# A change to a kernel

A Trainium2 kernel in raw Bass for eight cores. Each change is traced through the code before it is run; then its result is given, and at the end why.

## The inputs

From the reference program:

~~~python
kernel_name = 'mk_prb_d1_jaxref_1024_361a39'
def setup_inputs(seed: int = 0):
    np.random.seed(seed)
    _w = jnp.asarray
    def _L0_attn_setup():
        import jax, jax.numpy as jnp
        import numpy as np
        D_MODEL = 1024
        D_STATE = 128
        BATCH = 8
        SEQ = 4096
        key = jax.random.key(seed)
        ks = jax.random.split(key, 10)
        s = 0.1
        return {'x': jax.random.normal(ks[0], (BATCH, SEQ, D_MODEL), dtype=jnp.float32), 'Wi': jax.random.normal(ks[1], (D_STATE, D_MODEL), dtype=jnp.float32) * 0.02, 'bi': jnp.zeros((D_STATE,), dtype=jnp.float32), 'Ws': jax.random.normal(ks[2], (D_STATE, D_MODEL), dtype=jnp.float32) * 0.02, 'bs': jnp.zeros((D_STATE,), dtype=jnp.float32), 'Wo': jax.random.normal(ks[3], (D_MODEL, D_STATE), dtype=jnp.float32) * 0.02, 'bo': jnp.zeros((D_MODEL,), dtype=jnp.float32), 'A': jax.random.normal(ks[4], (D_STATE, D_STATE), dtype=jnp.float32) * s, 'B': jax.random.normal(ks[5], (D_STATE, D_STATE), dtype=jnp.float32) * s, 'C': jax.random.normal(ks[6], (D_STATE, D_STATE), dtype=jnp.float32) * s}
    _L0_attn_in = _L0_attn_setup()
    def _L0_ffn_setup():
        import jax, jax.numpy as jnp
        import numpy as np
        B, S, H, E, I, K = (2, 2048, 1024, 8, 1024, 2)
        ALPHA, LIMIT = (1.702, 7.0)
        key = jax.random.key(seed)
        ks = jax.random.split(key, 5)
        sc = 0.02
        return {'hidden_states': jax.random.normal(ks[0], (B, S, H), jnp.float32), 'router_weight': jax.random.normal(ks[1], (H, E), jnp.float32) * sc, 'gate_up_proj': jax.random.normal(ks[2], (E, H, 2 * I), jnp.float32) * sc, 'gate_up_proj_bias': jnp.zeros((E, 2 * I), jnp.float32), 'down_proj': jax.random.normal(ks[3], (E, I, H), jnp.float32) * sc, 'down_proj_bias': jnp.zeros((E, H), jnp.float32)}
    _L0_ffn_in = _L0_ffn_setup()
    _d = {
        "L0_attn_x": _L0_attn_in["x"],
        "L0_attn_Wi": _L0_attn_in["Wi"],
        "L0_attn_bi": _L0_attn_in["bi"],
        "L0_attn_Ws": _L0_attn_in["Ws"],
        "L0_attn_bs": _L0_attn_in["bs"],
        "L0_attn_Wo": _L0_attn_in["Wo"],
        "L0_attn_bo": _L0_attn_in["bo"],
        "L0_attn_A": _L0_attn_in["A"],
        "L0_attn_B": _L0_attn_in["B"],
        "L0_attn_C": _L0_attn_in["C"],
        "L0_ffn_router_weight": _L0_ffn_in["router_weight"],
        "L0_ffn_gate_up_proj": _L0_ffn_in["gate_up_proj"],
        "L0_ffn_gate_up_proj_bias": _L0_ffn_in["gate_up_proj_bias"],
        "L0_ffn_down_proj": _L0_ffn_in["down_proj"],
        "L0_ffn_down_proj_bias": _L0_ffn_in["down_proj_bias"],
    }
    _x0 = _d["L0_attn_x"]
    _d["L0_attn_x"] = jax.random.normal(jax.random.fold_in(jax.random.key(seed), 1), (2, 8192, 1024), dtype=_x0.dtype)
    del _x0
    return _d
~~~

## The kernel

This version passes the check below. Parts that the changes do not touch are left out, as marked.

~~~python
import numpy as np
import concourse.bass as bass
import concourse.mybir as mybir
from contextlib import ExitStack
from concourse.bass_utils import run_bass_kernel_spmd
F32 = mybir.dt.float32
BF16 = mybir.dt.bfloat16
I32 = mybir.dt.int32
U32 = mybir.dt.uint32
AX = mybir.AxisListType.X
ALU = mybir.AluOpType
ACT = mybir.ActivationFunctionType
DM = 1024
NTOK = 2048
W = 128
LCH = 32
NCH = NTOK // LCH
WCH = 96
WOFF = W - WCH
NSTEP = WCH + LCH
TW = W + NTOK
NDC = DM // 128
NT = NTOK // 128
# ... lines 24 to 28 left out
NB = 39
GR = 3
NG = NB // GR
NR = 3
GUS = 2 * NI * NDC
GH = GUS // 2
# ... lines 35 to 44 stand in the diff
        self.engine = engine
        self.values = {}
    def inc(self, ins, sem):
        self.values[sem.name] = self.values.get(sem.name, 0) + 1
        ins.then_inc(sem, 1)
        return sem, self.values[sem.name]
    def after(self, mark):
        self.engine.wait_ge(mark[0], mark[1])
def build_nc():
    nc = bass.Bass("TRN2", target_bir_lowering=False)
    def din(name, shape):
        return nc.dram_tensor(name, shape, F32, kind="ExternalInput").ap()
    d_xm = din("xm", [NTOK, DM])
    d_xw = din("xw", [W, DM])
    d_dmask = din("dmask", [128, 1])
    d_eye = din("eye", [128, 128])
    d_AT = din("AT", [128, 128])
    d_BT = din("BT", [128, 128])
    d_CT = din("CT", [128, 128])
    d_WiT = din("WiT", [128, NDC, 128])
    d_WsT = din("WsT", [128, NDC, 128])
    d_WoT = din("WoT", [128, DM])
    d_Wr = din("Wr", [128, NDC, 8])
    d_bi = din("bi", [128, 1])
    d_bs = din("bs", [128, 1])
# ... lines 70 to 81 stand in the diff
    wgu_at = -(-nc.sbuf_base // 32) * 32
    wd_at = wgu_at + 2 * NR * GUS
    with ExitStack() as es:
        def sb(name, shape, dt):
            return es.enter_context(nc.sbuf_tensor(name, shape, dt))
        def ps(name, shape, dt):
            return es.enter_context(nc.psum_tensor(name, shape, dt))
        def sem(name):
            return es.enter_context(nc.semaphore(name))
        wgu = sb("wgu", [128, NR * GUS], BF16)
        wd = sb("wd", [128, NR * DNS], BF16)
        xg = sb("xg", [128, GR, DM], BF16)
        mix = sb("mix", [128, 13 * 512], BF16)
        actT = sb("actT", [128, GR, DM], BF16)
        zbuf = sb("zbuf", [128, 3, DM], BF16)
        SPb = sb("SPb", [128, 1 + TW], BF16)
        Dt = sb("Dt", [128, TW + LCH], BF16)
        G = sb("G", [128, NTOK], BF16)
# ... lines 100 to 104 left out
        sI16 = sb("sI16", [128, 128], BF16)
        sI32 = sb("sI32", [128, 128], F32)
        sWoT = sb("sWoT", [128, DM], BF16)
        sWr = sb("sWr", [128, NDC, 8], BF16)
        sbi = sb("sbi", [128, 1], F32)
        sbs = sb("sbs", [128, 1], F32)
        brow = sb("brow", [56, 2 * NI], BF16)
        sdm = sb("sdm", [128, 1], F32)
# ... lines 113 to 119 stand in the diff
        epst = sb("epst", [128, 1], F32)
        ohm = sb("ohm", [128, NT, 8], BF16)
# ... lines 122 to 128 stand in the diff
        lx0 = sb("lx0", [128, NG, NR], U32)
        lx1 = sb("lx1", [128, NG, NR], U32)
        lxd = sb("lxd", [128, NG, NR], U32)
        pgu = [ps("pg0", [128, 512], F32), ps("pu0", [128, 512], F32),
               ps("pg1", [128, 512], F32), ps("pu1", [128, 512], F32)]
        py = [ps("py0", [128, 512], F32), ps("py1", [128, 512], F32)]
        ptr = ps("ptr", [128, 1024], BF16)
        pch = ps("pch", [128, 512], F32)
# ... lines 137 to 141 left out
        tmpi = wd[:, 2 * DNS + TW:3 * DNS].bitcast(I32)
        def tm(lo, shape, of=tmp):
            n = 1
            for k in shape:
                n *= k
            names = "abc"[:len(shape)]
            flat = of[:, lo:lo + n]
            if len(shape) == 1:
                return flat
            return flat.rearrange("p (%s) -> p %s" % (" ".join(names), " ".join(names)),
                                  **{x: k for x, k in zip(names, shape)})
        r8 = [tm(128 * i, [NT, 8]) for i in range(3)]
        oh = tm(384, [2, NT, 8])
        smask = tm(640, [8, NT])
        m12 = tm(768, [4, NT])
        wk = tm(832, [2, NT])
        slot = tm(864, [2, NT])
        slotp = tm(896, [2, NT])
        sloti = tm(928, [2, NT], tmpi)
# ... lines 161 to 166 stand in the diff
        gexp = tm(2144, [NG, 9])
        gev = tm(2272, [NG, 9])
        lis = tm(2400, [NG, NR])
        bsrc = tm(2144, [136])
        brest = tm(2304, [136])
# ... lines 172 to 174 left out
        xT = mix[:, 3584:3584 + GR * DM].rearrange("p (i f) -> p i f", f=DM)
        ohp = mix[:, 0:4096].rearrange("p (k t f) -> p k t f", k=2, f=128)
        eqb = mix[:, 4096:4096 + 32 * NB].rearrange("p (i b) -> p i b", b=NB)
        rmap = wgu[:, GUS:GUS + 32 * NB * 4].rearrange("p (i b v) -> p i b v", b=NB, v=4)
        sWiT = actT[:, 0].rearrange("p (d f) -> p d f", f=128)
        sWsT = actT[:, 1].rearrange("p (d f) -> p d f", f=128)
        sdbo = brow[0:11, 0:DM]
        sgub = brow[32:56, :]
        ys_bf = SPb[:, 0:NTOK]
        w11 = Dt[0:11, 0:NTOK]
        pxt = [ptr[:], py[1][:].bitcast(BF16)]
        plog = pgu[3][:, 0:128].rearrange("p (t e) -> p t e", e=8)
        prank = py[0][:, 0:128].rearrange("p (t e) -> p t e", e=8)
        ptot = py[0][:, 128:256].rearrange("p (t e) -> p t e", e=8)
        pmap = pgu[2][:, 0:NB * 4].rearrange("p (b v) -> p b v", v=4)
        def XN(t):
            return xg[:, 0] if t == NT else wgu[:, t * DM:(t + 1) * DM]
        def XR(t):
            at = (t // 4) * GUS + (t % 4) * 2 * DM if t < 12 else GH + (t - 12) * 2 * DM
            return wgu[:, at:at + 2 * DM].bitcast(F32)
# ... lines 195 to 200 stand in the diff
        s_wr = sem("s_wr")
        s_proj = sem("s_proj")
        s_const = sem("s_const")
        s_late = sem("s_late")
        s_x = [sem("s_x%d" % i) for i in range(NT + 1)]
# ... lines 206 to 216 left out
        s_z = [sem("s_z%d" % i) for i in range(3)]
        s_zr = [sem("s_zr%d" % i) for i in range(8)]
        s_y = sem("s_y")
# ... lines 220 to 225 left out
        s_map = sem("s_map")
        s_gu = sem("s_gu")
        s_ta = sem("s_ta")
        s_dn = sem("s_dn")
        s_tx = sem("s_tx")
# ... lines 231 to 236 stand in the diff
        s_u = sem("s_u")
        s_sp = sem("s_sp")
        s_sigw = sem("s_sigw")
        s_ae = sem("s_ae")
        s_sig = sem("s_sig")
        s_yev = sem("s_yev")
        s_step = sem("s_step")
        s_w11 = sem("s_w11")
        s_ys = sem("s_ys")
        s_v = sem("s_v")
# ... lines 247 to 254 left out
        s_idx = sem("s_idx")
        s_tab = sem("s_tab")
        s_lx = sem("s_lx")
        s_wtm = sem("s_wtm")
        s_gate = sem("s_gate")
        s_up = sem("s_up")
        s_tw = sem("s_tw")
# ... lines 262 to 267 stand in the diff
        XND = 16 * NT // 2
# ... lines 269 to 275 stand in the diff
            for dst, src in [(sWiT, d_WiT), (sWsT, d_WsT), (sbi[:], d_bi), (sbs[:], d_bs)]:
                g.dma_start(dst, src).then_inc(s_proj, 16)
            for dst, src in [(sAT[:], d_AT), (sBT[:], d_BT), (sCT[:], d_CT), (sdm[:], d_dmask),
                             (stri[:], d_tri), (rc[:], d_rc), (sI32[:], d_eye)]:
                g.dma_start(dst, src).then_inc(s_const, 16)
            g.wait_ge(s_x[NT], 16)
            g.dma_start(wd[:, 0:DNS], d_Wd[0:128, :]).then_inc(s_wd, 16)
            g.dma_start(sWoT[:], d_WoT).then_inc(s_late, 16)
            g.dma_start(brow[0:8, 0:DM], d_dbr).then_inc(s_late, 16)
            g.wait_ge(s_xnd[0], XND)
            g.wait_ge(s_xt, NT // 2)
            g.dma_start(wgu[:, 0:GH], d_W0[0:128, :]).then_inc(s_w0, 16)
            g.wait_ge(s_xnd[1], XND)
            g.wait_ge(s_xt, NT)
# ... lines 290 to 296 stand in the diff
                g.indirect_dma_start(out=xg[:, j % GR], out_offset=None, in_=d_xn,
                                     in_offset=bass.IndirectOffsetOnAxis(ap=gidx[:, j:j + 1], axis=0),
                                     bounds_check=last_token, oob_is_err=True).then_inc(s_xg[j % GR], 16)
            def load(dst, src, index, k, arrived):
                for place in range(1 if k == 0 else 0, NR):
                    g.indirect_dma_start(out=dst(place), out_offset=None, in_=src,
                                         in_offset=bass.IndirectOffsetOnAxis(ap=index[:, k, place:place + 1], axis=0),
                                         bounds_check=last_weight, oob_is_err=False).then_inc(arrived, 16)
            def load0(k):
# ... lines 306 to 308 left out
                else:
                    g.wait_ge(s_gu, 6 * k - 3)
                load(lambda p: wgu[:, p * GUS:p * GUS + GH], d_W0, lx0, k, s_l0)
            def load1(k):
                if k > 0:
                    g.wait_ge(s_gu, 6 * k)
# ... lines 315 to 321 left out
                load(lambda p: wd[:, p * DNS:(p + 1) * DNS], d_Wd, lxd, k, s_ld)
            gather(0)
            load0(0)
            gather(1)
# ... lines 326 to 347 stand in the diff
            for t in range(NT):
                s.dma_start(X(t), d_xm[t * 128:(t + 1) * 128, :]).then_inc(s_x[t], 16)
            s.dma_start(X(NT), d_xw[:, :]).then_inc(s_x[NT], 16)
            s.wait_ge(s_split, 3)
            for k in range(3):
                s.dma_start(d_gub[k], bpart[:, k, 0:128]).then_inc(s_bout, 16)
                s.dma_start(d_bo[k], bpart[:, k, 128:136]).then_inc(s_bout, 16)
# ... lines 355 to 377 stand in the diff
            def load_offset(name, table, top):
                reg = t.alloc_register(name)
                t.reg_load(reg, table)
                return reg, t.snap(reg, donate=True, min_val=0, max_val=2 * top,
                                   guaranteed_mod_val=0, out_of_modulus=1024)
            def ring_matmul(out, lhs, tile, at, value, o, start, stop):
                rhs = tile[:, bass.ds((value + 2 * o) // 2, 512)]
                ins = t.matmul(out, lhs, rhs, start=start, stop=stop, skip_group_check=True)
                t.free_register(lowered.lower(rhs.offset * 2 + at))
                return ins
            def x_transposes(tc):
# ... lines 389 to 393 left out
                for dc in range(NDC):
                    ins = t.transpose(pxt[tc % 2][:, dc * 128:(dc + 1) * 128],
                                      XN(tc)[:, dc * 128:(dc + 1) * 128], sI16[:])
                ins.then_inc(s_xt, 1)
            def logits(tc):
# ... lines 399 to 401 left out
                for dc in range(NDC):
                    ins = t.matmul(plog[:, tc, :], xfm[:, tc % 8, dc, :], sWr[:, dc, :],
                                   start=(dc == 0), stop=(dc == NDC - 1), skip_group_check=True)
                ins.then_inc(s_log, 1)
            def u_and_sp(q):
# ... lines 407 to 414 left out
                for dc in range(NDC):
                    ins = t.matmul(pgu[0][:, 0:n], sWiT[:, dc, :], xfm[:, c0:c0 + nt, dc, :],
                                   start=(dc == 0), stop=(dc == NDC - 1))
# ... lines 418 to 420 left out
                for dc in range(NDC):
                    ins = t.matmul(pgu[1][:, 0:n], sWsT[:, dc, :], xfm[:, c0:c0 + nt, dc, :],
                                   start=(dc == 0), stop=(dc == NDC - 1))
                ins.then_inc(s_ms, 1)
            def D_rows(q):
                n = 512 if q < 4 else 128
                c0 = W + 512 * q if q < 4 else 0
                bank = pgu[2 - 2 * (q % 2)]
# ... lines 429 to 433 left out
                elif q >= 2:
                    t.wait_ge(s_D, q - 1)
                t.matmul(bank[:, 0:n], sAT[:], SPb[:, c0:c0 + n],
                         start=True, stop=False, skip_group_check=True)
                t.matmul(bank[:, 0:n], sBT[:], u_bf[:, c0:c0 + n],
                         start=False, stop=True, skip_group_check=True).then_inc(s_md, 1)
# ... lines 440 to 449 left out
            def chain(n):
                if n == 0:
                    t.wait_ge(s_D, 5)
                else:
                    t.wait_ge(s_step, n)
                if n % 8 == 0:
                    b0 = WOFF + n
                    inj = Dt[:, b0:b0 + NTOK].rearrange("p (c l) -> p l c", l=LCH)[:, 0:8, :]
                    t.matmul(pch[:].rearrange("p (l c) -> p l c", c=NCH), sI16[:], inj,
                             start=True, stop=False, skip_group_check=True)
                if n == 0:
                    rhs = gz[:]
                elif n <= WCH:
                    rhs = gw[:, ((n - 1) % 2) * NCH:((n - 1) % 2) * NCH + NCH]
                else:
                    rhs = G[:, n - 1 - WCH:NTOK:LCH]
                t.matmul(pch[:, (n % 8) * NCH:(n % 8 + 1) * NCH], sAT[:], rhs,
                         start=False, stop=True, skip_group_check=True).then_inc(s_mstep, 1)
            for n in range(PRE[0]):
                chain(n)
            t.wait_ge(s_cnt, 1)
            t.matmul(py[0][:, 128:256], ones[:], ohm[:].rearrange("p t e -> p (t e)"),
                     start=True, stop=True, skip_group_check=True)
            t.matmul(py[0][:, 0:128], stri[:, 0], ohm[:].rearrange("p t e -> p (t e)"),
                     start=True, stop=True, skip_group_check=True).then_inc(s_rank, 1)
            for n in range(PRE[0], PRE[0] + PRE[1]):
                chain(n)
            for i in range(2 * NT):
                if i % NT == 0:
                    t.wait_ge(s_ohp, 2 + 2 * (i // NT))
                ins = t.matmul(pgu[2][:, 0:NB * 4], ohp[:, i // NT, i % NT, :],
# ... lines 481 to 483 left out
            def bank_free(k, turn):
                if turn > 0 and TURNS[turn - 1] >= 6 and k == NG - 1:
# ... lines 486 to 488 left out
                elif TURNS[turn - 1] < 6:
# ... lines 490 to 492 left out
            def x_group(k, i):
# ... lines 494 to 496 left out
                elif i == 0:
# ... lines 498 to 500 left out
                for q in range(NDC):
                    ins = t.transpose(ptr[:, q * 128:(q + 1) * 128], xg[:, i, q * 128:(q + 1) * 128], sI16[:])
                ins.then_inc(s_tx, 1)
            def act_group(k, u):
                bank_free(k, TURNS.index(u))
                t.wait_ge(s_act, 6 * k + u + 1)
                for q in range(4):
# ... lines 508 to 519 stand in the diff
                    else:
# ... lines 521 to 528 stand in the diff
                    else:
                        t.wait_ge(s_w11, q)
# ... lines 531 to 554 stand in the diff
                h, i = divmod(u, GR)
                j = GR * k + i
                n = 6 * k + u
                if i == 0:
# ... lines 559 to 567 left out
                pg, pu = pgu[2 * (n % 2)], pgu[2 * (n % 2) + 1]
                oe = ohe[32:56, j:j + 1].to_broadcast([24, 128])
                t.matmul(pg[:], oe, sgub[:, h * 512:(h + 1) * 512],
                         start=True, stop=False, skip_group_check=True)
                t.matmul(pu[:], oe, sgub[:, NI + h * 512:NI + (h + 1) * 512],
                         start=True, stop=False, skip_group_check=True)
                for dc in range(NDC):
                    o = h * GH + dc * 1024
                    lhs = xT[:, i, dc * 128:(dc + 1) * 128]
                    ring_matmul(pg[:], lhs, wgu, wgu_at, at, o, False, dc == NDC - 1)
                    ins = ring_matmul(pu[:], lhs, wgu, wgu_at, at, o + 512, False, dc == NDC - 1)
# ... lines 579 to 587 stand in the diff
                unit = 6 + i
                if i == 0:
                    if k == 0:
                        t.wait_ge(s_wd, 16)
                    t.wait_ge(s_ld, 16 * (2 + NR * k))
                reg, at = load_offset("dn%d" % j, rgt[0:1, 1, j:j + 1], (NR - 1) * DNS)
                for n in range(2):
                    if j > 0:
                        t.wait_ge(s_yev, 2 * j - 1 + n)
                    for ic in range(NDC):
                        if n == 0 and ic % 4 == 0:
                            t.wait_ge(s_ae, 6 * k + i + 1 + 3 * (ic // 4))
                        ins = ring_matmul(py[n][:], actT[:, i, ic * 128:(ic + 1) * 128], wd, wd_at, at,
# ... lines 601 to 608 stand in the diff
                        x_group(k + 1, i)
                t.free_register(reg)
            for n in range(PRE[0] + PRE[1], NPRE):
                chain(n)
            t.wait_ge(s_tab, 3)
            t.wait_ge(s_bias, 32)
            for i in range(GR):
                x_group(0, i)
            for k in range(NG):
                for u in range(6):
# ... lines 619 to 624 stand in the diff
        def _(v):
            c = Count(v)
            v.memset(gz[:], 0.0).then_inc(s_init, 1)
            v.memset(epst[:], EPS).then_inc(s_init, 1)
# ... lines 629 to 636 left out
            def moments(tc):
                b = tc % 2
                v.wait_ge(s_x[tc], 16)
# ... lines 640 to 645 left out
            def normalize(tc):
# ... lines 647 to 650 left out
                c.inc(v.tensor_scalar(XN(tc), X(tc), mv[:, b, 0:1], sd[:, b, 1:2],
                                      ALU.subtract, ALU.mult), s_xn)
# ... lines 653 to 669 left out
            down8 = rc[:, 78:86].unsqueeze(1).to_broadcast([128, NT, 8])
            def bc8(a):
                return a.unsqueeze(2).to_broadcast([128, NT, 8])
            def one_hot(k, src, best):
                m = c.inc(v.reduce_max(m12[:, best], src, AX), s_v)
                c.after(m)
                m = c.inc(v.tensor_tensor(r8[1], src, bc8(m12[:, best]), ALU.is_equal), s_v)
# ... lines 677 to 681 left out
                return c.inc(v.tensor_tensor(oh[:, k], r8[2], bc8(m12[:, 2]), ALU.is_equal), s_v)
# ... lines 683 to 686 left out
            m = c.inc(v.scalar_tensor_tensor(r8[0], oh[:, 0], -1e30, plog, ALU.mult, ALU.add), s_v)
# ... lines 688 to 699 left out
            m = c.inc(v.tensor_tensor_scan(r8[0].rearrange("p t e -> p (t e)"),
                                           smask.rearrange("p e t -> p (e t)"),
                                           r8[1].rearrange("p t e -> p (t e)"), 0.0, ALU.mult, ALU.add), s_v)
            c.after(m)
            m = c.inc(v.tensor_tensor(cmpk, cum[:, :, NT - 1:NT].to_broadcast([128, 8, 15]),
                                      rc[:, 94:109].unsqueeze(1).to_broadcast([128, 8, 15]), ALU.is_gt), s_v)
# ... lines 706 to 709 left out
            m = c.inc(v.tensor_scalar(ex8[:, 1, 0:8], ex8[:, 0, 0:8], 1.0, None, ALU.add), s_v)
            c.after(m)
            m = c.inc(v.tensor_tensor_scan(ex8[:, 3, 0:8], rc[:, 86:94], ex8[:, 1, 0:8], 0.0,
                                           ALU.mult, ALU.add), s_v)
# ... lines 714 to 717 left out
            m = c.inc(v.scalar_tensor_tensor(r8[1], first.unsqueeze(1).to_broadcast([128, NT, 8]), 128.0,
                                             r8[2], ALU.mult, ALU.add), s_v)
# ... lines 720 to 722 left out
            m = c.inc(v.tensor_mul(r8[1], r8[0], oh[:, 0]), s_v)
            m2 = c.inc(v.tensor_mul(r8[2], r8[0], oh[:, 1]), s_v)
            c.after(m)
            c.inc(v.reduce_sum(slot[:, 0], r8[1], AX), s_v)
# ... lines 727 to 745 stand in the diff
            mw = c.inc(v.tensor_sub(vals[:, :, :, 3], wk, vals[:, :, :, 2]), s_v)
            c.after(m)
            slot32 = slot.rearrange("p k t -> p (k t)")
            m = c.inc(v.tensor_tensor(eqb, rc[:, 39:78].unsqueeze(1).to_broadcast([128, 32, NB]),
                                      slot32.unsqueeze(2).to_broadcast([128, 32, NB]), ALU.is_equal), s_v)
            c.after(m)
            c.after(mw)
            for k in range(2):
                c.inc(v.tensor_tensor(ohp[:, k], stri[:, 1].unsqueeze(1).to_broadcast([128, NT, 128]),
                                      slotp[:, k].unsqueeze(2).to_broadcast([128, NT, 128]),
                                      ALU.is_equal), s_ohp)
                sl = slice(k * NT, (k + 1) * NT)
                c.inc(v.tensor_mul(rmap[:, sl], eqb[:, sl].unsqueeze(3).to_broadcast([128, NT, NB, 4]),
                                   vals[:, k].unsqueeze(2).to_broadcast([128, NT, NB, 4])), s_ohp)
            iob = rc[:, 0:39]
            m = c.inc(v.tensor_tensor(ge[:, :, 0:8], iob.unsqueeze(2).to_broadcast([128, NB, 8]),
                                      first.unsqueeze(1).to_broadcast([128, NB, 8]), ALU.is_ge), s_v)
            c.after(m)
            m = c.inc(v.reduce_sum(fj[:, 0], ge[:, :, 0:8], AX), s_v)
            c.after(m)
            c.inc(v.tensor_scalar(ohe[32:56], fj[32:56, 0], rc[32:56, 160:161], None, ALU.is_equal), s_tab)
            def ring(dst, lo):
                m = c.inc(v.tensor_mul(li24, ge[:, :, 0:8],
                                       rc[:, lo:lo + 8].unsqueeze(1).to_broadcast([128, NB, 8])), s_v)
                c.after(m)
                m = c.inc(v.reduce_sum(fj[:, 1 + dst], li24, AX), s_v)
                c.after(m)
                return c.inc(v.tensor_copy(rgt[:, dst], fj[:, 1 + dst]), s_tab)
            m = ring(0, 109)
            c.after(m)
            ring(1, 117)
# ... lines 777 to 787 stand in the diff
            c.after(m2)
            c.inc(v.tensor_add(wtm[:, :, 0:8], r8[0], r8[1]), s_wtm)
            grp = ex8[:, 0, 0:8]
            old = ex8[:, 3, 0:8]
            many = tm(1664, [8, 13])
            m = c.inc(v.tensor_tensor(many, first.unsqueeze(2).to_broadcast([128, 8, 13]),
                                      rc[:, 135:148].unsqueeze(1).to_broadcast([128, 8, 13]), ALU.is_ge), s_v)
# ... lines 795 to 797 left out
            m = c.inc(v.tensor_tensor(many, ex8[:, 2, 0:8].unsqueeze(2).to_broadcast([128, 8, 13]),
                                      rc[:, 134:147].unsqueeze(1).to_broadcast([128, 8, 13]), ALU.is_gt), s_v)
# ... lines 800 to 802 left out
            def load_index(dst, due):
                m = c.inc(v.tensor_tensor(ex8[:, 1, 0:8], due, old, ALU.max), s_v)
                c.after(m)
                m = c.inc(v.tensor_tensor(gexp, rc[:, 0:NG].unsqueeze(2).to_broadcast([128, NG, 9]),
                                          ex8[:, 1, 0:9].unsqueeze(1).to_broadcast([128, NG, 9]),
                                          ALU.is_equal), s_v)
                c.after(m)
                m = c.inc(v.tensor_mul(gev, gexp, rc[:, 125:134].unsqueeze(1).to_broadcast([128, NG, 9])), s_v)
# ... lines 811 to 813 left out
                return c.inc(v.tensor_scalar(dst, lis, BIG, None, ALU.add), s_lx)
            m = load_index(lxd[:], grp)
            c.after(m)
            m = c.inc(v.tensor_tensor(grp, grp, rc[:, 148:156], ALU.subtract), s_v)
# ... lines 818 to 821 left out
            def xt_out(k, i):
                v.wait_ge(s_tx, GR * k + i + 1)
                c.inc(v.tensor_copy(xT[:, i], ptr[:]), s_xT)
            for i in range(GR):
                xt_out(0, i)
            def elementwise(n):
                gt, sg, ut = el_g[n % 2], el_s[n % 2], el_u[n % 3]
                v.wait_ge(s_gu, n + 1)
                if n >= 2:
                    v.wait_ge(s_act, n - 1)
                c.inc(v.tensor_scalar(gt, pgu[2 * (n % 2)][:], LIMIT, None, ALU.min), s_gate)
                if n >= 3:
                    v.wait_ge(s_ta, n - 2)
                mu = c.inc(v.tensor_scalar(ut, pgu[2 * (n % 2) + 1][:], LIMIT, -LIMIT, ALU.min, ALU.max), s_up)
                v.wait_ge(s_sig, n + 1)
                m = c.inc(v.tensor_mul(sg, gt, sg), s_tw)
# ... lines 838 to 861 stand in the diff
            c = Count(a)
            def std(tc):
                b = tc % 2
                a.wait_ge(s_var, tc + 1)
# ... lines 866 to 879 left out
            def u_and_sp(q):
# ... lines 881 to 883 left out
                c.inc(a.activation(u_bf[:, c0:c0 + n], pgu[0][:, 0:n], ACT.Identity, bias=sbi[:]), s_u)
                a.wait_ge(s_ms, q + 1)
                c.inc(a.activation(SPb[:, 1 + c0:1 + c0 + n], pgu[1][:, 0:n], ACT.Identity, bias=sbs[:]), s_sp)
# ... lines 887 to 896 left out
            for q in range(5):
                n = 512 if q < 4 else 128
                c0 = W + 512 * q if q < 4 else 0
                bank = pgu[2 - 2 * (q % 2)]
                a.wait_ge(s_md, q + 1)
                if q < 4:
                    c.inc(a.copy(Dt[:, c0:c0 + n], bank[:, 0:n]), s_D)
                else:
                    c.inc(a.activation(Dt[:, 0:n], bank[:, 0:n], ACT.Copy, scale=sdm[:, 0:1]), s_D)
            def chain(n):
                a.wait_ge(s_mstep, n + 1)
                if n < WCH:
                    dst = gw[:, (n % 2) * NCH:(n % 2) * NCH + NCH]
                else:
                    dst = G[:, n - WCH:NTOK:LCH]
                c.inc(a.activation(dst, pch[:, (n % 8) * NCH:(n % 8 + 1) * NCH], ACT.Tanh), s_step)
            for n in range(PRE[0]):
                chain(n)
            a.wait_ge(s_dw, 1)
# ... lines 916 to 931 stand in the diff
                i, h = u % GR, u // GR
                a.wait_ge(s_ta, 6 * k + u + 1)
                c.inc(a.copy(actT[:, i, h * 512:(h + 1) * 512], ptr[:, 0:512]), s_ae)
            def sigmoid(n):
                a.wait_ge(s_gate, n + 1)
                c.inc(a.activation(el_s[n % 2], el_g[n % 2], ACT.Sigmoid, scale=ALPHA), s_sig)
# ... lines 938 to 944 stand in the diff
                                   scale=wsl[:, b:b + 1]), s_yev)
            for k in range(NG):
                for u in range(6):
                    if u == 0 and k > 0:
# ... lines 949 to 970 stand in the diff
    rc[:, 78:86] = 8 - np.arange(8)
    rc[:, 86:94] = 1
    rc[:, 94:109] = 128 * np.arange(1, 16)
    g = np.array([e % NR for e in range(NEXP)]) * GUS * 2
    d = np.array([e % NR for e in range(NEXP)]) * DNS * 2
    rc[:, 109:117] = np.diff(g, prepend=0)
    rc[:, 117:125] = np.diff(d, prepend=0)
    for m in range(1, NEXP):
        rc[:, 125 + m] = m * 128 + p - BIG
    rc[:, 134:148] = GR * np.arange(14)
# ... lines 981 to 987 stand in the diff
                L0_ffn_router_weight, L0_ffn_gate_up_proj, L0_ffn_gate_up_proj_bias,
                L0_ffn_down_proj, L0_ffn_down_proj_bias):
    f = lambda a: np.ascontiguousarray(np.asarray(a), dtype=np.float32)
    x = f(L0_attn_x).reshape(16384, DM)
# ... lines 992 to 998 left out
    com["eye"] = np.eye(128, dtype=np.float32)
    com["AT"] = np.ascontiguousarray(A.T)
    com["BT"] = np.ascontiguousarray(B.T)
    com["CT"] = np.ascontiguousarray(C.T)
    com["WiT"] = np.ascontiguousarray(Wi.T.reshape(NDC, 128, 128).transpose(1, 0, 2))
    com["WsT"] = np.ascontiguousarray(Ws.T.reshape(NDC, 128, 128).transpose(1, 0, 2))
    com["WoT"] = np.ascontiguousarray(Wo.T)
    com["Wr"] = np.ascontiguousarray(Wr.reshape(NDC, 128, 8).transpose(1, 0, 2))
# ... lines 1007 to 1009 left out
    for h in range(2):
        com["W%d" % h] = np.ascontiguousarray(gu[:, :, :, :, h]).reshape(NEXP * 128, GUS // 2)
    com["Wd"] = np.ascontiguousarray(dwn.reshape(NEXP, NDC, 128, DM).transpose(0, 2, 1, 3)).reshape(NEXP * 128, DNS)
    gb = np.concatenate([gub[:, 0::2], gub[:, 1::2]], axis=1)
    com["bias"] = np.concatenate([gb.reshape(128, 128), bo.reshape(128, 8)], axis=1)
    com["dbr"] = np.ascontiguousarray(dwb)
    tri = np.zeros((128, 2, 128), np.float32)
    tri[:, 0] = np.triu(np.ones((128, 128), np.float32), 1)
    tri[:, 1] = np.arange(128)
    com["tri"] = tri
    com["consts"] = constants()
    in_maps = []
    for c in range(8):
        m = dict(com)
        r0 = c * NTOK
        m["xm"] = np.ascontiguousarray(x[r0:r0 + NTOK])
        if c % 4 == 0:
            m["xw"] = np.zeros((W, DM), np.float32)
            m["dmask"] = np.zeros((128, 1), np.float32)
        else:
            m["xw"] = np.ascontiguousarray(x[r0 - W:r0])
            m["dmask"] = np.ones((128, 1), np.float32)
# ... lines 1032 to 1034 left out
def kernel(**inputs):
# ... lines 1036 to 1039 left out
    out = np.concatenate([np.asarray(res.results[c]["y"]) for c in range(8)], axis=0)
    return out.reshape(2, 8192, DM)
~~~

## The check

Each version is built for the chip and then run in the instruction-level simulator with its race detector on. The run must end, and the outputs must be finite and agree with the reference within bounds. A version can fail by a data race, a semaphore race, a deadlock, NaN or inf, wrong values, a read of memory that it has not written, or a refusal by the build. The simulator fills memory that was never written with NaN and refuses most reads of bytes that still belong to an earlier tile. The race detector takes semaphore waits and drains, with what follows from them, as order. Queue order serves between TensorE's matmuls and transposes, except in the row-tile case below; on another engine it does not order a compute instruction's write after an earlier compute instruction's read, whatever the distance. It also counts as data races, when nothing orders them, two engines on one PSUM bank and 32-partition quadrant, reads included; two matmuls from different row tiles of one tiling mode into one bank and quadrant; and two Pool instructions in which different Q7 cores both read or both write the same 16 partitions, the cores being counted from each operand's start partition. A wait on an engine's compute instruction covers its earlier compute instructions. Most reads of SBUF or PSUM bytes last written under another tensor's name are refused, padding included.

## Change 1, to the kernel above

~~~diff
--- before.py
+++ after.py
@@ -35,10 +35,9 @@
 DNS = NI * NDC
 BIG = 4096.0
 UNITS = 9
+YS_G = 6
 PRE = (6, 12, 6)
 NPRE = sum(PRE)
-YS_S = UNITS * (NG - 1) + 1
-W11_S = YS_S + 4
 TURNS = (0, 1, 2, 3, 4, 6, 5, 7, 8)
 class Count:
     def __init__(self, engine):
@@ -70,12 +69,12 @@
     d_bias = din("bias", [128, 136])
     d_dbr = din("dbr", [NEXP, DM])
     d_tri = din("tri", [128, 2, 128])
-    d_rc = din("consts", [128, 192])
+    d_rc = din("consts", [128, 200])
     d_W0 = din("W0", [NEXP * 128, GUS // 2])
     d_W1 = din("W1", [NEXP * 128, GUS // 2])
     d_Wd = din("Wd", [NEXP * 128, DNS])
     d_y = nc.dram_tensor("y", [NTOK, DM], F32, kind="ExternalOutput").ap()
-    d_z = nc.dram_tensor("z", [NB * 128, DM], BF16, kind="Internal").ap()
+    d_z = nc.dram_tensor("z", [2 * NTOK + 128, DM], BF16, kind="Internal").ap()
     d_xn = nc.dram_tensor("xn", [NTOK, DM], BF16, kind="Internal").ap()
     d_gub = nc.dram_tensor("gub", [3, 128, 128], BF16, kind="Internal").ap()
     d_bo = nc.dram_tensor("bo3", [3, 128, 8], BF16, kind="Internal").ap()
@@ -113,7 +112,7 @@
         bpart = sb("bpart", [128, 3, 136], BF16)
         stri = sb("stri", [128, 2, 128], BF16)
         ones = sb("ones", [128, 128], BF16)
-        rc = sb("rc", [128, 192], F32)
+        rc = sb("rc", [128, 200], F32)
         bn = sb("bn", [128, 2, 2, 6], F32)
         mv = sb("mv", [128, 2, 2], F32)
         sd = sb("sd", [128, 2, 2], F32)
@@ -122,7 +121,7 @@
         wtm = sb("wtm", [128, NT, 11], F32)
         vals = sb("vals", [128, 2, NT, 4], BF16)
         gidx = sb("gidx", [128, NB], U32)
-        zidx = sb("zidx", [128, 2, NT], U32)
+        sidx = sb("sidx", [128, NB], U32)
         wsl = sb("wsl", [128, NB], F32)
         rgt = sb("rgt", [128, 2, NB], U32)
         ohe = sb("ohe", [56, NB], BF16)
@@ -161,6 +160,7 @@
         ex8 = tm(960, [4, 16])
         cmpk = tm(1024, [8, 15])
         fj = tm(1152, [4, NB])
+        fji = tm(1152, [4, NB], tmpi)
         ge = tm(1312, [NB, 9])
         li24 = tm(1664, [NB, 8])
         pm_sb = tm(1984, [NB, 4])
@@ -195,6 +195,8 @@
         def ZR(t, k):
             at = (1 + t % 8 // 4) * GUS + GH + (t % 4 * 2 + k) * DM
             return wgu[:, at:at + DM]
+        def att_bank(n):
+            return pch if n < 10 or n % 5 == 0 else pgu[(n - 11) % 5]
         def X(t):
             return xwt if t == NT else xln[:, t * DM:(t + 1) * DM]
         s_eye = sem("s_eye")
@@ -231,6 +233,7 @@
         s_mstep = sem("s_mstep")
         s_mw = sem("s_mw")
         s_mys = sem("s_mys")
+        s_mat = sem("s_mat")
         s_cmb = sem("s_cmb")
         s_std = sem("s_std")
         s_xfm = sem("s_xfm")
@@ -262,6 +265,7 @@
         s_act = sem("s_act")
         s_xT = sem("s_xT")
         s_state = sem("s_state")
+        s_xa = sem("s_xa")
         s_out = sem("s_out")
         block = es.enter_context(nc.Block())
         N_CONST = 7
@@ -269,7 +273,7 @@
         @block.gpsimd
         def _(g):
             last_token = g.to_reg(NTOK - 1)
-            last_slot = g.to_reg(NB * 128 - 1)
+            last_row = g.to_reg(2 * NTOK + 127)
             last_weight = g.to_reg(NEXP * 128 - 1)
             g.dma_start(sI16[:], d_eye).then_inc(s_eye, 16)
             g.dma_start(sWr[:], d_Wr).then_inc(s_wr, 16)
@@ -290,7 +294,7 @@
             g.dma_start(wgu[:, GH:GUS], d_W1[0:128, :]).then_inc(s_w1, 16)
             def gather(j):
                 if j == 0:
-                    g.wait_ge(s_idx, 2)
+                    g.wait_ge(s_idx, 1)
                     g.wait_ge(s_xt, NT + 1)
                 if j >= GR:
                     g.wait_ge(s_tx, j - GR + 1)
@@ -326,22 +330,27 @@
             gather(2)
             load1(0)
             loadd(0)
+            def scatter(b):
+                if b == 0:
+                    g.wait_ge(s_idx, 3)
+                g.wait_ge(s_yev, 2 * (b + 1))
+                g.indirect_dma_start(out=d_z, out_offset=bass.IndirectOffsetOnAxis(ap=sidx[:, b:b + 1], axis=0),
+                                     in_=zbuf[:, b % 3], in_offset=None, bounds_check=last_row,
+                                     oob_is_err=True).then_inc(s_z[b % 3], 16)
             for k in range(1, NG):
                 for i in range(GR):
                     gather(GR * k + i)
+                if k > 1:
+                    scatter(GR * (k - 1) - 1)
                 load0(k)
                 load1(k)
+                scatter(GR * (k - 1))
+                scatter(GR * (k - 1) + 1)
                 loadd(k)
-            g.wait_ge(s_gu, 6 * NG)
+            for b in range(NB - GR - 1, NB):
+                scatter(b)
             for i in range(3):
                 g.wait_ge(s_z[i], 16 * NG)
-            for i in range(NT):
-                if i >= 8:
-                    g.wait_ge(s_cmb, 2 * (i - 7))
-                for k in range(2):
-                    g.indirect_dma_start(out=ZR(i, k), out_offset=None, in_=d_z,
-                                         in_offset=bass.IndirectOffsetOnAxis(ap=zidx[:, k, i:i + 1], axis=0),
-                                         bounds_check=last_slot, oob_is_err=True).then_inc(s_zr[i % 8], 16)
         @block.sync
         def _(s):
             s.dma_start(bsrc, d_bias).then_inc(s_bsrc, 16)
@@ -355,23 +364,19 @@
             s.wait_ge(s_bout, 96)
             s.dma_start(sgub, d_gub.rearrange("k (e c) f -> (k e) (c f)", e=8)).then_inc(s_bias, 16)
             s.dma_start(brow[8:11, 0:DM], d_bo.rearrange("k p f -> k (p f)")).then_inc(s_bias, 16)
-            def z_out(b):
-                s.wait_ge(s_yev, 2 * (b + 1))
-                s.dma_start(d_z[b * 128:(b + 1) * 128, :], zbuf[:, b % 3]).then_inc(s_z[b % 3], 16)
-            for b in range(NB - GR):
-                z_out(b)
             for i in range(NT):
                 if i == 0:
                     s.wait_ge(s_gu, 6 * NG - 3)
                 if i == 12:
                     s.wait_ge(s_gu, 6 * NG)
                 s.dma_start(XR(i), d_xm[i * 128:(i + 1) * 128, :]).then_inc(s_x[i], 16)
-            for b in range(NB - GR, NB):
-                z_out(b)
+            for i in range(3):
+                s.wait_ge(s_z[i], 16 * NG)
             for i in range(NT):
-                s.wait_ge(s_out, 2 * (i + 1))
-                s.dma_start(d_y[i * 128:(i + 1) * 128, :], XR(i)).then_inc(s_y, 16)
-            s.wait_ge(s_y, 16 * NT)
+                if i >= 8:
+                    s.wait_ge(s_cmb, 2 * (i - 7))
+                for k in range(2):
+                    s.dma_start(ZR(i, k), d_z[k * NTOK + i * 128:k * NTOK + (i + 1) * 128, :]).then_inc(s_zr[i % 8], 16)
         @block.tensor
         def _(t):
             lowered = t.get_value_cache()
@@ -508,12 +513,12 @@
                     ins = t.transpose(ptr[:, q * 128:(q + 1) * 128],
                                       el_u[u % 3][:, q * 128:(q + 1) * 128], sI16[:])
                 ins.then_inc(s_ta, 1)
-            def background(k, unit):
-                n = UNITS * k + unit
-                if NPRE + n < NSTEP:
-                    chain(NPRE + n)
-                elif YS_S <= n < W11_S:
-                    q = n - YS_S
+            def background(k, unit, b):
+                n = NPRE + 2 * (UNITS * k + unit) + b
+                if n < NSTEP:
+                    chain(n)
+                elif k == YS_G and b == 0 and 1 <= unit < 5:
+                    q = unit - 1
                     if q == 0:
                         t.wait_ge(s_step, NSTEP)
                         t.wait_ge(s_state, 4)
@@ -521,8 +526,8 @@
                         t.wait_ge(s_ys, q)
                     t.matmul(pch[:], sCT[:], G[:, q * 512:(q + 1) * 512],
                              start=True, stop=True).then_inc(s_mys, 1)
-                elif W11_S <= n:
-                    q = n - W11_S
+                elif k == YS_G and b == 0 and unit >= 5:
+                    q = unit - 5
                     if q == 0:
                         t.wait_ge(s_ys, 4)
                         t.wait_ge(s_wtm, 1)
@@ -531,24 +536,36 @@
                     for i in range(4):
                         ins = t.transpose(pch[0:11, i * 128:(i + 1) * 128], wtm[:, q * 4 + i, :], sI32[:])
                     ins.then_inc(s_mw, 1)
-            def combine(n):
+                elif k == NG - 1 and unit >= 4:
+                    attention(2 * (unit - 4) + b)
+            def attention(n):
                 i, h = divmod(n, 2)
                 cols = slice(h * 512, (h + 1) * 512)
                 if n == 0:
                     t.wait_ge(s_w11, 4)
-                    t.wait_ge(s_ys, 4)
                     t.wait_ge(s_late, 32)
+                elif n <= 10:
+                    t.wait_ge(s_xa, n)
+                elif n < 15:
                     t.wait_ge(s_up, 6 * NG)
-                if n >= 4:
-                    t.wait_ge(s_out, n - 3)
-                bank = pgu[n % 4]
+                else:
+                    t.wait_ge(s_xa, n - 4)
+                bank = att_bank(n)
                 t.matmul(bank[:], ys_bf[:, i * 128:(i + 1) * 128], sWoT[:, cols],
                          start=True, stop=False, skip_group_check=True)
                 t.matmul(bank[:], w11[:, i * 128:(i + 1) * 128], sdbo[:, cols],
-                         start=False, stop=False, skip_group_check=True)
+                         start=False, stop=True, skip_group_check=True).then_inc(s_mat, 1)
+            def combine(n):
+                i, h = divmod(n, 2)
+                cols = slice(h * 512, (h + 1) * 512)
+                if n < 4:
+                    t.wait_ge(s_xa, 2 * NT)
+                else:
+                    t.wait_ge(s_out, n - 3)
                 if h == 0:
                     t.wait_ge(s_zr[i % 8], 32 * (i // 8 + 1))
-                t.matmul(bank[:], sI16[:], ZR(i, 0)[:, cols], start=False, stop=False, skip_group_check=True)
+                bank = pgu[n % 4]
+                t.matmul(bank[:], sI16[:], ZR(i, 0)[:, cols], start=True, stop=False, skip_group_check=True)
                 t.matmul(bank[:], sI16[:], ZR(i, 1)[:, cols],
                          start=False, stop=True, skip_group_check=True).then_inc(s_cmb, 1)
             def gate_up(k, u):
@@ -579,9 +596,11 @@
                     if dc == NDC - 1:
                         ins.then_inc(s_gu, 1)
                     if dc == 2:
-                        background(k, u)
+                        background(k, u, 0)
                     if dc == 3 and u >= 2:
                         act_group(k, u - 2)
+                    if dc == 5:
+                        background(k, u, 1)
                 t.free_register(reg)
             def down(k, i):
                 j = GR * k + i
@@ -601,8 +620,8 @@
                                           ic * 1024 + n * 512, ic == 0, ic == NDC - 1)
                         if ic == NDC - 1:
                             ins.then_inc(s_dn, 1)
-                        if ic == 3 and n == 0:
-                            background(k, unit)
+                        if ic == 3:
+                            background(k, unit, n)
                     if n == 0 and i < 2:
                         act_group(k, 4 + i)
                     elif n == (i < 2) and k + 1 < NG:
@@ -619,6 +638,8 @@
                     gate_up(k, u)
                 for i in range(GR):
                     down(k, i)
+            for n in range(10, 2 * NT):
+                attention(n)
             for n in range(2 * NT):
                 combine(n)
         @block.vector
@@ -727,19 +748,17 @@
             c.after(m2)
             m = c.inc(v.reduce_sum(slot[:, 1], r8[2], AX), s_v)
             c.after(m)
-            mz = c.inc(v.tensor_copy(zidx[:], slot), s_idx)
             m = c.inc(v.tensor_copy(sloti, slot), s_v)
             c.after(m)
             m = c.inc(v.tensor_scalar(sloti, sloti, 127, None, ALU.bitwise_and), s_v)
             c.after(m)
             m = c.inc(v.tensor_copy(slotp, sloti), s_v)
             c.after(m)
-            c.after(mz)
             m = c.inc(v.tensor_sub(slot, slot, slotp), s_v)
             v.wait_ge(s_sigw, 1)
             mw = c.inc(v.tensor_scalar(wk[:, 1], wk[:, 0], -1.0, 1.0, ALU.mult, ALU.add), s_v)
             c.inc(v.tensor_copy(vals[:, :, :, 0], rc[:, 158:159].unsqueeze(2).to_broadcast([128, 2, NT])), s_v)
-            c.inc(v.tensor_copy(vals[:, :, :, 1], rc[:, 161:177].unsqueeze(1).to_broadcast([128, 2, NT])), s_v)
+            c.inc(v.tensor_copy(vals[:, :, :, 1], rc[:, 161:193].rearrange("p (k t) -> p k t", k=2)), s_v)
             c.after(mw)
             mw = c.inc(v.tensor_copy(vals[:, :, :, 2], wk), s_v)
             c.after(mw)
@@ -777,11 +796,17 @@
             v.wait_ge(s_map, 1)
             m = c.inc(v.tensor_copy(pm_sb, pmap), s_v)
             c.after(m)
-            m = c.inc(v.scalar_tensor_tensor(fj[:, 0], pm_sb[:, :, 1], 128.0, pm_sb[:, :, 0],
+            m = c.inc(v.scalar_tensor_tensor(fj[:, 3], pm_sb[:, :, 1], 128.0, pm_sb[:, :, 0],
                                              ALU.mult, ALU.add), s_v)
             c.after(m)
-            c.inc(v.tensor_scalar(gidx[:], fj[:, 0], -1.0, 0.0, ALU.add, ALU.max), s_idx)
+            m = c.inc(v.tensor_scalar(fji[:, 2], fj[:, 3], -1.0, None, ALU.add), s_v)
+            c.after(m)
+            c.inc(v.tensor_scalar(gidx[:].bitcast(I32), fji[:, 2], NTOK - 1, None, ALU.bitwise_and), s_idx)
             c.inc(v.tensor_add(wsl[:], pm_sb[:, :, 2], pm_sb[:, :, 3]), s_idx)
+            m = c.inc(v.tensor_scalar(fj[:, 1], fj[:, 3], 0.0, rc[:, 159:160], ALU.is_equal, ALU.mult), s_v)
+            c.after(m)
+            m = c.inc(v.scalar_tensor_tensor(sidx[:], fj[:, 3], -1.0, fj[:, 1], ALU.add, ALU.add), s_idx)
+            c.after(m)
             c.after(m_wtm)
             m = c.inc(v.tensor_mul(r8[0], oh[:, 0], bc8(wk[:, 0])), s_v)
             m2 = c.inc(v.tensor_mul(r8[1], oh[:, 1], bc8(wk[:, 1])), s_v)
@@ -838,24 +863,35 @@
                 c.after(mu)
                 c.after(m)
                 c.inc(v.scalar_tensor_tensor(ut, ut, 1.0, sg, ALU.add, ALU.mult), s_act)
+            def attention(n):
+                i, h = divmod(n, 2)
+                cols = slice(h * 512, (h + 1) * 512)
+                v.wait_ge(s_mat, n + 1)
+                if h == 0:
+                    v.wait_ge(s_x[i], 32)
+                c.inc(v.tensor_add(XR(i)[:, cols], att_bank(n)[:], XR(i)[:, cols]), s_xa)
             for k in range(NG):
-                if k == NG - 1:
+                if k == YS_G:
                     v.wait_ge(s_step, NSTEP)
                     for q in range(4):
                         sl = slice(q * 512, (q + 1) * 512)
                         c.inc(v.tensor_add(G[:, sl], G[:, sl], SPb[:, 1 + W + q * 512:1 + W + (q + 1) * 512]),
                               s_state)
                 for u in range(6):
+                    if k == NG - 1 and u >= 4:
+                        attention(2 * (u - 4))
+                        attention(2 * (u - 4) + 1)
                     elementwise(6 * k + u)
                 if k + 1 < NG:
                     for i in range(GR):
                         xt_out(k + 1, i)
+            for n in range(4, 2 * NT):
+                attention(n)
             for n in range(2 * NT):
                 i, h = divmod(n, 2)
                 cols = slice(h * 512, (h + 1) * 512)
                 v.wait_ge(s_cmb, n + 1)
-                if h == 0:
-                    v.wait_ge(s_x[i], 32)
+                v.wait_ge(s_xa, n + 1)
                 c.inc(v.tensor_add(XR(i)[:, cols], pgu[n % 4][:], XR(i)[:, cols]), s_out)
         @block.scalar
         def _(a):
@@ -916,16 +952,16 @@
             c.inc(a.activation(wk[:, 0], m12[:, 3], ACT.Sigmoid), s_sigw)
             for n in range(PRE[0], NPRE):
                 chain(n)
-            def background(k, unit):
-                n = UNITS * k + unit
-                if NPRE + n < NSTEP:
-                    chain(NPRE + n)
-                elif YS_S <= n < W11_S:
-                    q = n - YS_S
+            def background(k, unit, b):
+                n = NPRE + 2 * (UNITS * k + unit) + b
+                if n < NSTEP:
+                    chain(n)
+                elif k == YS_G and b == 0 and 1 <= unit < 5:
+                    q = unit - 1
                     a.wait_ge(s_mys, q + 1)
                     c.inc(a.copy(ys_bf[:, q * 512:(q + 1) * 512], pch[:]), s_ys)
-                elif W11_S <= n:
-                    q = n - W11_S
+                elif k == YS_G and b == 0 and unit >= 5:
+                    q = unit - 5
                     a.wait_ge(s_mw, q + 1)
                     c.inc(a.copy(w11[:, q * 512:(q + 1) * 512], pch[0:11, :]), s_w11)
             def act_out(k, u):
@@ -938,7 +974,7 @@
             def y_out(b, h):
                 a.wait_ge(s_dn, 2 * b + h + 1)
                 if b == 0:
-                    a.wait_ge(s_idx, 3)
+                    a.wait_ge(s_idx, 2)
                 if b >= 3 and h == 0:
                     a.wait_ge(s_z[b % 3], 16 * (b // 3))
                 c.inc(a.activation(zbuf[:, b % 3, h * 512:(h + 1) * 512], py[h][:], ACT.Copy,
@@ -949,22 +985,28 @@
                         y_out(GR * k - 1, 1)
                     if u > 0:
                         sigmoid(6 * k + u - 1)
-                    background(k, u)
+                    background(k, u, 0)
                     if u >= 2:
                         act_out(k, u - 2)
+                    background(k, u, 1)
                 for i in range(GR):
                     if i == 0:
                         sigmoid(6 * k + 5)
                     else:
                         y_out(GR * k + i - 1, 1)
-                    background(k, 6 + i)
+                    background(k, 6 + i, 0)
                     if i < 2:
                         act_out(k, 4 + i)
                     y_out(GR * k + i, 0)
+                    background(k, 6 + i, 1)
             y_out(NB - 1, 1)
+            for i in range(NT):
+                a.wait_ge(s_out, 2 * (i + 1))
+                a.dma_start(d_y[i * 128:(i + 1) * 128, :], XR(i)).then_inc(s_y, 16)
+            a.wait_ge(s_y, 16 * NT)
     return nc
 def constants():
-    rc = np.zeros((128, 192), np.float32)
+    rc = np.zeros((128, 200), np.float32)
     p = np.arange(128, dtype=np.float32)
     rc[:, 0:39] = np.arange(39)
     rc[:, 39:78] = 128 * np.arange(39)
@@ -981,7 +1023,8 @@
     rc[:, 150:156] = 1
     rc[:, 158] = p + 1
     rc[:, 160] = p % 8 + 1
-    rc[:, 161:177] = np.arange(16)
+    rc[:, 159] = 2 * NTOK + 1 + p
+    rc[:, 161:193] = np.arange(32)
     return rc
 def prep_inputs(L0_attn_x, L0_attn_Wi, L0_attn_bi, L0_attn_Ws, L0_attn_bs,
                 L0_attn_Wo, L0_attn_bo, L0_attn_A, L0_attn_B, L0_attn_C,
~~~

### Trace

1. Hunks in order.
- Constants: `YS_G = 6` replaces `YS_S`/`W11_S`.
- DRAM: `d_z` becomes [4224, 1024], indexed by token row instead of by slot.
- `rc` and `consts` grow to 200 columns. `zidx` becomes `sidx`. `fji` is an int view of `fj`.
- `att_bank` picks `pch` or `pgu`. New semaphores are `s_mat` and `s_xa`.
- Pool: `scatter` replaces the `d_z` gathers.
- Sync: it loses `z_out` and the `d_y` stores, and gains plain ZR loads.
- TensorE: two background calls per unit; attention is split from combine.
- Vector: builds `sidx` and adds attention into XR.
- Scalar: matching background calls; it issues the `d_y` stores.
- Host constants: columns 159 and 161:193.

2. Background count. n = 24 + 2(9k+unit) + b. First n is 24 at k=0. The last chain, n=127, falls at 9k+unit = 51, b=1, which is k=5, unit 6. Group 6 is therefore free for ys (units 1-4) and w11 (units 5-8). TensorE and ScalarE use the same tests and order.
- Unit u on TensorE: bg 0 at dc 2, `act_group(k,u-2)` at dc 3, bg 1 at dc 5. ScalarE: bg 0, `act_out(u-2)`, bg 1.
- Down: bg 0, n=0 finishes, `act_group(4+i)`, bg 1 in n=1. ScalarE: bg 0, `act_out`, `y_out(..,0)`, bg 1. Of TensorE's products, `y_out` h=0 needs only the n=0 one, so there is no cycle between TensorE and ScalarE here.

3. ys and w11 placement. VectorE at k=6 waits `s_step` 128, met in down(5,0), then adds G and SPb. TensorE q=0 waits `s_step` and `s_state` 4, so ScalarE's write of `ys_bf` over SPb follows the adds. w11 overwrites Dt after the last injection, n=120, whose chain ends in `s_step` 128.

4. Attention banks. n=0..9 run at k=12, units 4-8, on `pch`. n=0 waits `s_w11` 4; n=1..10 wait `s_xa` n, so each previous reader is done. n=11..14 use `pgu[0..3]` after `s_up` 78, the last VectorE read of the gate/up banks. n=15 returns to `pch` and waits `s_xa` 11, which covers n=10's add. n=16 uses `pgu[0]` and waits 12, covering n=11. Combine n=0..3 wait `s_xa` 32; later ones wait `s_out` n-3. Bank reuse is ordered.

5. Does VectorE deadlock in group 12? Before elementwise(76) it runs attention 0 and 1, which need `s_mat` 2 (TensorE unit 4) and `s_x[0]` 32. Sync loads XR(0) after `s_gu` 75, which is unit 2. TensorE n=1 waits `s_xa` 1, which VectorE gives after n=0. Attention 2 and 3 precede elementwise(77) and need unit 5; TensorE n=2 waits `s_xa` 2, already given. n=5 in down(12,0) waits for attention(4), after elementwise(77), which needs sigmoid(77), first in ScalarE's down. No cycle appears.

6. XR and ZR space. XR(0..11) lie in first halves of wgu after `s_gu` 75; XR(12..15) and all ZR lie in second halves after `s_gu` 78, waited on the same Sync queue. ZR(i) for i=8 waits `s_cmb` 2, so ZR(0) was consumed. `s_zr` waits 32 then 64, with the second pair issued only after the first was consumed. Clean.

7. Index arithmetic. Values are p+1 and k*16+t, so `fj[:,3]` = 2048k+128t+p+1, or 0 for padding. The values 0..31 and 1..128 are exact in bf16. `gidx` is (value-1)&2047, and padding gives 2047, legal. `sidx` is value-1, or for padding -1+4097+p = 4096+p, at most 4223 = `last_row`. `fji[:,2]` overlays the old `fj[:,2]`, read by ring(1)'s copy; the wait after `pm_sb` covers that. The four rows end at 1308, below 1312. `s_idx` order is gidx 1, wsl 2, sidx 3; the waits 1, 2 and 3 match.

8. Pool order. k=1 issues scatters 0, 1; k=2 issues 2, then 3, 4; k=12 issues 32, 33, 34; the tail is 35..38. Each slot gets 13, so 16*13 = `16 * NG`. `y_out(b)` needs scatter(b-3): for b=3k-3 and 3k-2 it was issued in iteration k-1, for b=3k-1 early in iteration k. Scatter(3k-4) needs `y_out(3k-4,1)`, done at u=0 of group k-1, before load0(k)'s own wait. `loadd`'s waits are left out. No cycle shows in printed lines.

9. Do two scatters write the same DRAM bytes unordered? Inside one scatter each p has its own dump row, so duplicates do not occur. Across scatters, `rc[:, 159] = 2 * NTOK + 1 + p` does not depend on b: every padding entry at partition p goes to row 4096+p. Order comes from `g.wait_ge(s_yev, 2 * (b + 1))`, which says block b was produced; through `y_out`'s `s_z` wait that covers scatter(b-3), not b-1 or b-2.

10. Can two blocks at distance 1 or 2 both hold padding? 4096 assignments fill 32 blocks, and eight experts each round up, so about 36 of the 39 are used on typical counts. The remaining trailing blocks, such as 37 and 38, are wholly padding and both write rows 4096..4223. Scatter(38) is issued after `s_yev` 78, with no wait on scatter(37)'s `s_z[1]`. The final `s_z` waits come after all are issued. The Trainium skill's DMA page says two DMAs through one queue are not ordered in their writes, and nothing orders them across engines. The old `z_out` wrote `d_z[b * 128:(b + 1) * 128, :]`, disjoint for every b, so this overlap is new. A detector that instead takes the scatter's `out=d_z` as the whole tensor meets the overlap even sooner, between scatters 0 and 1.

11. Does the overlap affect values? Sync reads only rows 0..4095 after all three `s_z` totals, and padding data has zero weight. Numerically harmless; only the ordering is at fault.

12. Remaining places. `d_y` stores on ScalarE wait `s_out` 2(i+1), and `s_y` is waited in full. SBUF grows by 28 bytes for the index and 32 for `rc`. The operands are legal: a tensor_scalar with an immediate and a [128,1] pointer, and a bitwise op on int views.

13. Weighing. Deadlock, banks and values close by the waits traced. The open point is the unordered write of the shared dump rows of `d_z` by neighbouring scatters, present whenever two trailing blocks are empty. The forecast is a data race in DRAM; the doubt is whether the detector follows indirect writes.

Verdict before the run: it fails with a data race (chance of passing: 45 in 100).

### Result

The version failed with a data race.

~~~text
RaceCondition: Single-core race (core 0)
WRITE(z) without proper synchronization with prior op WRITE(z) that updates s_z0 to 208, but this WRITE only waited on s_z0 >= 192. Both are SDMA packets (numbered per (queue, engine) ring, over the whole run, in the order their producers registered them): prior is packet #207 on SWDGE queue 0 (qPoolDynamic) engine 0; current is packet #208 on SWDGE queue 0 (qPoolDynamic) engine 0: same ring (engine 0), but no packet from #207 up to (not including) #208 carries DMB or WB, and a bit on the later packet itself orders nothing before it. Remedy: DMB or WB on the earlier packet (or one between them [cut]
Prior Instruction I-380 :  PL DMACopy out=[dt.bfloat16@z_set:[[1024, 4224], [1, 1024]]] in=[dt.bfloat16@zbuf_set:[[3072, 128], [1, 1024]], dt.uint32@sidx_set+36:[[39, 128], [1, 1]], R[Pool_val_4223_48]] queue=qPoolDynamic mode=Copy oob_is_err=True cce_op=AluOpType.bypass single_packet=False ant_dge_precooked=False  update:S[s_z0]+=16
Current Instruction I-382 :  PL DMACopy out=[dt.bfloat16@z_set:[[1024, 4224], [1, 1024]]] in=[dt.bfloat16@zbuf_set+1024:[[3072, 128], [1, 1024]], dt.uint32@sidx_set+37:[[39, 128], [1, 1]], R[Pool_val_4223_48]] queue=qPoolDynamic mode=Copy oob_is_err=True cce_op=AluOpType.bypass single_packet=False ant_dge_precooked=False  update:S[s_z1]+=16
~~~

## Trying a fix

Steps 9 and 10 found it. `sidx_set+36` and `+37` are scatters 36 and 37; 208 is 16*13, scatter 36's completion, while 192 is only scatter 33's. The message is cut inside its remedy. Each block needs its own dump rows, which keeps the scatters overlapped, unlike a wait.

~~~diff
--- before.py
+++ after.py
@@ -75,5 +75,5 @@
     d_Wd = din("Wd", [NEXP * 128, DNS])
     d_y = nc.dram_tensor("y", [NTOK, DM], F32, kind="ExternalOutput").ap()
-    d_z = nc.dram_tensor("z", [2 * NTOK + 128, DM], BF16, kind="Internal").ap()
+    d_z = nc.dram_tensor("z", [2 * NTOK + NB * 128, DM], BF16, kind="Internal").ap()
     d_xn = nc.dram_tensor("xn", [NTOK, DM], BF16, kind="Internal").ap()
     d_gub = nc.dram_tensor("gub", [3, 128, 128], BF16, kind="Internal").ap()
@@ -274,5 +274,5 @@
         def _(g):
             last_token = g.to_reg(NTOK - 1)
-            last_row = g.to_reg(2 * NTOK + 127)
+            last_row = g.to_reg(2 * NTOK + NB * 128 - 1)
             last_weight = g.to_reg(NEXP * 128 - 1)
             g.dma_start(sI16[:], d_eye).then_inc(s_eye, 16)
@@ -804,5 +804,8 @@
             c.inc(v.tensor_scalar(gidx[:].bitcast(I32), fji[:, 2], NTOK - 1, None, ALU.bitwise_and), s_idx)
             c.inc(v.tensor_add(wsl[:], pm_sb[:, :, 2], pm_sb[:, :, 3]), s_idx)
-            m = c.inc(v.tensor_scalar(fj[:, 1], fj[:, 3], 0.0, rc[:, 159:160], ALU.is_equal, ALU.mult), s_v)
+            m = c.inc(v.tensor_scalar(fj[:, 0], fj[:, 3], 0.0, None, ALU.is_equal), s_v)
+            c.after(m)
+            m = c.inc(v.scalar_tensor_tensor(fj[:, 1], rc[:, 39:78], rc[:, 159:160], fj[:, 0],
+                                             ALU.add, ALU.mult), s_v)
             c.after(m)
             m = c.inc(v.scalar_tensor_tensor(sidx[:], fj[:, 3], -1.0, fj[:, 1], ALU.add, ALU.add), s_idx)
~~~

Padding at partition p of block b now goes to row 4096+128b+p, at most 9087, so no two scatters share a row; real rows are unique already. The values are exact in fp32. `fj[:, 0]` is free, since its reader was waited for before `pm_sb`. `d_z` grows in DRAM only, and one Vector instruction is added. What remains is a second fault later in the tail, which the stop at scatter 37 would have hidden. Chance of passing: 83 in 100.

The patched version passed the check.

The pass confirms that the dump rows were the only fault the check met; the patched version was not run on a chip. It cures the fault: Pool gains no wait between the scatters (the one new wait, `c.after(m)`, is Vector's, on its own added instruction) and all of the change stays, at the price of `d_z` growing from 4224 to 9088 rows. "Each block needs its own dump rows" asks for too much: scatter(b-3) is already waited for, so three sets of rows would do. No other place needs mending.

## Why change 1 failed

The deciding rule is in the Trainium skill's DMA page: within one ring a later write is not ordered after an earlier one, and nothing is ordered across engines. Before the change, `d_z[b * 128:(b + 1) * 128, :]` gave each block rows of its own.

By the printed code a chip should not give wrong values from this: Sync reads only rows 0 to 4095, after all three `s_z` totals, so nobody reads the contested rows (not run on a chip). Only the checker objects.

The trace in hindsight. The forecast of a data race was right, and steps 9 and 10 decided it. The recount gives 13 scatters per slot, last chain at k=5 unit 6, fill rows 4096 to 4223, and 28 plus 32 bytes.

Step 10's count of about 36 used blocks was an estimate; its example pair was 37 and 38, while the run met 36 and 37. Step 8 left `loadd`'s waits open, as they are not printed. The first report falling there, not at scatters 0 and 1, indicates that the detector follows the indexed rows, and the pass of the patched version, which only moves rows apart, agrees. That settles the doubt in step 13. No second fault showed.

To carry over. When a block-indexed store becomes an indirect scatter with a shared dump row for padding, check that each scatter waits for the completion count of every earlier scatter that can hit that row, or give such scatters separate dump rows; a wait on the producer, where the producer has not itself waited for those scatters, or the same queue, does not order the writes.
